# A change to a kernel

A Trainium2 kernel in Tile for eight cores. Each change is traced through the code before it is run; then its result is given, and at the end why.

## The inputs

From the reference program:

~~~python
kernel_name = 'mk_adaln_d1_jaxref_r8_cb75fe'
~~~

The reference program's inputs, by name, type and shape, before any split over the cores:

~~~text
L0_attn_hidden_states: bfloat16 [16, 256, 128]
L0_attn_in_proj_w: bfloat16 [128, 512]
L0_attn_conv_w: bfloat16 [256, 4]
L0_attn_conv_b: bfloat16 [256]
L0_attn_x_proj_w: bfloat16 [256, 96]
L0_attn_dt_proj_w: bfloat16 [64, 256]
L0_attn_dt_proj_b: bfloat16 [256]
L0_attn_dt_ln_w: bfloat16 [64]
L0_attn_b_ln_w: bfloat16 [16]
L0_attn_c_ln_w: bfloat16 [16]
L0_attn_A_log: bfloat16 [256, 16]
L0_attn_D_skip: bfloat16 [256]
L0_attn_out_proj_w: bfloat16 [256, 128]
L0_attn_input_ln_w: bfloat16 [128]
L0_attn_pre_moe_ln_w: bfloat16 [128]
L0_attn_gate_w: bfloat16 [128, 512]
L0_attn_up_w: bfloat16 [128, 512]
L0_attn_down_w: bfloat16 [512, 128]
L0_ffn_w1s: bfloat16 [128, 512]
L0_ffn_w2s: bfloat16 [128, 512]
L0_ffn_w3s: bfloat16 [512, 128]
L0_ffn_W1: bfloat16 [8, 128, 512]
L0_ffn_W2: bfloat16 [8, 128, 512]
L0_ffn_W3: bfloat16 [8, 512, 128]
L0_ffn_Wg: bfloat16 [128, 8]
L0_c: bfloat16 [16, 128]
L0_wmod: bfloat16 [128, 768]
~~~

## The kernel

This version passes the check below.

~~~python
import concourse.bass as bass
import concourse.tile as tile
from concourse import mybir
F32 = mybir.dt.float32
F32R = mybir.dt.float32r
F16 = mybir.dt.float16
BF16 = mybir.dt.bfloat16
AF = mybir.ActivationFunctionType
ALU = mybir.AluOpType
NB = 2
T = 256
P = 128
NS = 16
BIG = 1.0e36
LEAD = 6
def input_shard_spec():
    ax = ("core_a", "core_b", "hbm")
    return {
        "L0_attn_hidden_states": (ax, None, None),
        "L0_c": (ax, None),
    }
def kernel(tc, ins, outs):
    nc = tc.nc
    with tc.sbuf_pool(name="const", bufs=1) as cp, \
            tc.sbuf_pool(name="work", bufs=2) as wp, \
            tc.sbuf_pool(name="scan", bufs=3) as sp, \
            tc.psum_pool(name="pm", bufs=2) as pm, \
            tc.psum_pool(name="pd", bufs=2) as pd, \
            tc.psum_pool(name="pb", bufs=2) as pb, \
            tc.psum_pool(name="pacc", bufs=2) as pacc:
        body(tc, nc, ins, outs, cp, wp, sp, pm, pd, pb, pacc)
def body(tc, nc, ins, outs, cp, wp, sp, pm, pd, pb, pacc):
    V, S, G, PE, SY = nc.vector, nc.scalar, nc.gpsimd, nc.tensor, nc.sync
    A = lambda n: ins["L0_attn_" + n]
    Fi = lambda n: ins["L0_ffn_" + n]
    out = outs[0]
    LNEXP = "natural_log_exp_and_others"
    def ctile(shape, dt, name):
        return cp.tile(shape, dt, name=name)
    def mm(shape=None, dt=F32):
        return pm.tile(shape or [P, 512], dt, tag="mm", name="mm")
    col = lambda a: a.rearrange("(p o) -> p o", o=1)
    x_tok = wp.tile([P, NB, 2 * P], BF16, tag="x1", name="x_tok", bufs=1)
    stage = wp.tile([P, 4, 512], BF16, tag="act", name="stage", bufs=1)
    win, wg0, wu0 = stage[:, 0, :], stage[:, 1, :], stage[:, 2, :]
    wd0 = stage[:, 3, :].rearrange("p (c m) -> p c m", c=4)
    vecs = ctile([P, 8], BF16, "vecs")
    cT = ctile([P, NB], BF16, "cT")
    wmod = wp.tile([P, 768], BF16, tag="zt", name="wmod", bufs=1)
    cw = ctile([P, 2, 4], BF16, "cw")
    alog = ctile([P, 2, NS], BF16, "alog")
    xpw = ctile([P, 2, 96], BF16, "xpw")
    dtw0 = ctile([64, 256], BF16, "dtw0")
    brow0 = ctile([1, 256], BF16, "brow0")
    wout0 = ctile([P, 2, P], BF16, "wout0")
    wgate0 = ctile([P, 8], BF16, "wgate0")
    Wall = ctile([P, 9, 1536], BF16, "Wall")
    V.memset(vecs[:], 0.0)
    SY.dma_start(out=x_tok[:], in_=A("hidden_states")[:, :, :].rearrange("b (p j) h -> p b (j h)", j=2))
    S.dma_start(out=cT[:], in_=ins["L0_c"][:, :].rearrange("b d -> d b"))
    S.preload_act_table_set(LNEXP)
    SY.dma_start(out=wmod[:], in_=ins["L0_wmod"][:, :])
    SY.dma_start(out=win, in_=A("in_proj_w")[:, :])
    SY.dma_start(out=cw[:], in_=A("conv_w")[:, :].rearrange("(c p) k -> p c k", p=P))
    SY.dma_start(out=vecs[:, 0:1], in_=col(A("input_ln_w")[:]))
    SY.dma_start(out=alog[:], in_=A("A_log")[:, :].rearrange("(c p) n -> p c n", p=P))
    SY.dma_start(out=vecs[:, 5:7], in_=A("conv_b")[:].rearrange("(c p) -> p c", p=P))
    SY.dma_start(out=xpw[:], in_=A("x_proj_w")[:, :].rearrange("(c p) m -> p c m", p=P))
    SY.dma_start(out=vecs[0:64, 4:5], in_=col(A("dt_ln_w")[:]))
    SY.dma_start(out=vecs[64:80, 4:5], in_=col(A("b_ln_w")[:]))
    SY.dma_start(out=vecs[96:112, 4:5], in_=col(A("c_ln_w")[:]))
    SY.dma_start(out=dtw0[:], in_=A("dt_proj_w")[:, :])
    SY.dma_start(out=brow0[:, :], in_=A("dt_proj_b")[:].rearrange("(o f) -> o f", o=1))
    SY.dma_start(out=vecs[:, 2:4], in_=A("D_skip")[:].rearrange("(c p) -> p c", p=P))
    SY.dma_start(out=wout0[:], in_=A("out_proj_w")[:, :].rearrange("(c p) m -> p c m", p=P))
    SY.dma_start(out=vecs[:, 1:2], in_=col(A("pre_moe_ln_w")[:]))
    SY.dma_start(out=wg0, in_=A("gate_w")[:, :])
    SY.dma_start(out=wu0, in_=A("up_w")[:, :])
    SY.dma_start(out=wd0, in_=A("down_w")[:, :].rearrange("(c p) m -> p c m", p=P))
    SY.dma_start(out=wgate0[:], in_=Fi("Wg")[:, :])
    SY.dma_start(out=Wall[:, 8, 1024:1536].rearrange("p (c m) -> p c m", c=4), in_=Fi("w3s")[:, :].rearrange("(c p) m -> p c m", p=P))
    SY.dma_start(out=Wall[:, 8, 0:512], in_=Fi("w1s")[:, :])
    SY.dma_start(out=Wall[:, 8, 512:1024], in_=Fi("w2s")[:, :])
    SY.dma_start(out=Wall[:, 0:8, 0:512], in_=Fi("W1")[:, :, :].rearrange("e h i -> h e i"))
    SY.dma_start(out=Wall[:, 0:8, 512:1024], in_=Fi("W2")[:, :, :].rearrange("e h i -> h e i"))
    for e in range(8):
        SY.dma_start(out=Wall[:, e, 1024:1536].rearrange("p (c m) -> p c m", c=4),
                     in_=Fi("W3")[e, :, :].rearrange("(c p) m -> p c m", p=P))
    def diag(out_ap, in_ap, n):
        G.affine_select(out=out_ap, in_=in_ap, pattern=[[0, n], [-1, P]], compare_op=ALU.is_equal,
                        fill=0.0, base=0, channel_multiplier=1)
    def rsq(src, eps, name):
        l = wp.tile([P, T], F32, tag="rsl", name=name + "l")
        S.activation(out=l[:], in_=src, func=AF.Ln, bias=eps[:])
        r = wp.tile([P, T], F32, tag="rsr", name=name + "r")
        S.activation(out=r[:], in_=l[:], func=AF.Exp, scale=-0.5)
        return r
    recv = ctile([P, NB, 8, T], BF16, "recv")
    send = ctile([P, NB, T], BF16, "send")
    onesf = ctile([P, P], F32, "onesf")
    identb = ctile([P, P], BF16, "identb")
    cent32 = ctile([P, P], F32, "cent32")
    centb = ctile([P, P], BF16, "centb")
    epsln = ctile([P, 1], F32, "epsln")
    epsr = ctile([P, 1], F32, "epsr")
    meanr = ctile([P, P], F32R, "meanr")
    wmod32 = wp.tile([P, 768], F32, tag="PT", name="wmod32", bufs=2)
    identh = ctile([P, P], F16, "identh")
    onesr = ctile([P, T], F32R, "onesr")
    vec32 = ctile([P, 8], F32, "vec32")
    ncb = ctile([P, 2], F32, "ncb")
    lnw, premoe, catw = vec32[:, 0:1], vec32[:, 1:2], vec32[:, 4:5]
    mod = ctile([P, 6, NB], F32, "mod")
    Wk = ctile([P, 4, 256], F32R, "Wk")
    Wz = ctile([P, 256], F32R, "Wz")
    xw = ctile([P, 2, P], F32R, "xw")
    blk = ctile([P, P], F32R, "blk")
    dtw = ctile([P, 256], F32R, "dtw")
    brow = ctile([P, 256], F32R, "brow")
    aneg = ctile([P, 2, NS], F32, "aneg")
    dAs = [wp.tile([P, NS + 2, P], F32R, tag="dA%d" % c, name="dA", bufs=1) for c in range(2)]
    dD = ctile([P, 2, P], F32R, "dD")
    ones16 = ctile([P, P], F16, "ones16")
    sel = ctile([P, NS, P], F16, "sel")
    wout = ctile([P, 2, P], F32R, "wout")
    wg = ctile([P, 512], F32R, "wg")
    wu = ctile([P, 512], F32R, "wu")
    wd = ctile([P, 4, P], F32R, "wd")
    wgate = ctile([P, 8], F32, "wgate")
    identf = ctile([P, P], F32, "identf")
    tri = ctile([P, P], F16, "tri")
    iotaS = ctile([P, 768], F16, "iotaS")
    iota8 = ctile([P, 8], F32, "iota8")
    gbr = ctile([P, 2, P], F32, "gbr")
    it2 = ctile([P, 2, 8], F16, "it2")
    thr = ctile([P, 3], F32, "thr")
    ce = ctile([P, 8], F32, "ce")
    ones8 = ctile([P, 8], F32, "ones8")
    mhalf = ctile([P, 2], F32, "mhalf")
    sg = ctile([P, NB], F32, "sg")
    ec = ctile([P, NB], F32, "ec")
    sc = ctile([P, NB], F32, "sc")
    wgp = [ctile([P, 8], F32, "wgp%d" % b) for b in range(NB)]
    L0 = [ctile([P, 8], F32, "L0%d" % b) for b in range(NB)]
    hns = [ctile([P, T + 4], F32R, "hn%d" % b) for b in range(NB)]
    st = [dict() for _ in range(NB)]
    zeros = ctile([P, T], BF16, "zeros")
    keep = {}
    def warm(n):
        for _ in range(n):
            PE.matmul(keep["o"], lhsT=zeros[:, 0:P], rhs=zeros[:], start=keep["start"], stop=True, skip_group_check=True)
    def setup_first():
        V.memset(zeros[:], 0.0)
        keep.update(o=pacc.tile([P, T], F32, tag="yp", name="keep")[:], start=True)
        warm(8)
        G.memset(onesf[:], 1.0)
        G.affine_select(out=identb[:], in_=onesf[:], pattern=[[-1, P]], compare_op=ALU.is_equal, fill=0.0,
                        base=0, channel_multiplier=1)
        V.memset(epsln[:], 1e-5)
        V.memset(epsr[:], 1e-6)
        V.memset(meanr[:].bitcast(F32), 1.0 / P)
        V.memset(ones16[:], 1.0)
        for b in range(NB):
            V.memset(hns[b][:, 0:4].bitcast(F32), 0.0)
        V.tensor_scalar(out=cent32[:], in0=identb[:], scalar1=-1.0 / P, scalar2=None, op0=ALU.add)
        V.tensor_copy(out=centb[:], in_=cent32[:])
        G.tensor_copy(out=wmod32[:, 0:256], in_=wmod[:, 0:256])
        G.affine_select(out=sel[:], in_=ones16[:].unsqueeze(1).to_broadcast([P, NS, P]),
                        pattern=[[-1, NS], [0, P]], compare_op=ALU.is_equal, fill=0.0, base=-96,
                        channel_multiplier=1)
    def setup_mod():
        S.activation(out=ec[:], in_=cT[:], func=AF.Exp, scale=-1.0)
        S.activation(out=ec[:], in_=ec[:], func=AF.Ln, bias=1.0)
        S.activation(out=ec[:], in_=ec[:], func=AF.Exp, scale=-1.0)
        V.tensor_tensor(out=sc[:], in0=ec[:], in1=cT[:], op=ALU.mult)
    def mod_part(ks):
        pmod = mm([P, len(ks), NB])
        for i, k in enumerate(ks):
            PE.matmul(pmod[:, i, :], lhsT=wmod32[:, k * P:(k + 1) * P], rhs=sc[:], start=True, stop=True)
        yield
        for i, k in enumerate(ks):
            if k in (1, 4):
                V.tensor_scalar(out=mod[:, k, :], in0=pmod[:, i, :], scalar1=1.0, scalar2=None, op0=ALU.add)
            else:
                V.tensor_copy(out=mod[:, k, :], in_=pmod[:, i, :])
        yield
    def setup_wk():
        V.tensor_copy(out=vec32[:, 0:1], in_=vecs[:, 0:1])
        for h in range(2):
            if h:
                yield
            pw = pd.tile([P, 2, 256], F32, tag="pd", name="pw")
            for kk in range(2):
                for c in range(2):
                    PE.matmul(pw[:, kk, c * P:(c + 1) * P],
                              lhsT=cw[:, c, h * 2 + kk:h * 2 + kk + 1].to_broadcast([P, P]),
                              rhs=identb[:], start=True, stop=True)
            for kk in range(2):
                V.scalar_tensor_tensor(out=Wk[:, h * 2 + kk, :], in0=pw[:, kk, :], scalar=lnw, in1=win[:, 0:256],
                                       op0=ALU.mult, op1=ALU.mult)
        yield
        V.tensor_scalar(out=Wz[:], in0=win[:, 256:512], scalar1=lnw, scalar2=None, op0=ALU.mult)
    def setup_an():
        S.activation(out=aneg[:], in_=alog[:], func=AF.Exp)
        G.tensor_scalar(out=aneg[:], in0=aneg[:], scalar1=-1.0, scalar2=None, op0=ALU.mult)
        an2 = aneg[:].rearrange("p c n -> p (c n)")
        for i in range(0, 32, 8):
            diag(dAs[i // NS][:, i % NS:i % NS + 8, :], an2[:, i:i + 8].unsqueeze(2).to_broadcast([P, 8, P]), 8)
    def setup_b():
        V.memset(xw[:].bitcast(F32), 0.0)
        V.memset(dtw[:].bitcast(F32), 0.0)
        V.memset(brow[:].bitcast(F32), 0.0)
        V.memset(onesr[:].bitcast(F32), 1.0)
        V.memset(blk[:].bitcast(F32), 0.0)
        V.memset(blk[0:64, 0:64].bitcast(F32), 1.0 / 64)
        V.memset(blk[64:80, 64:80].bitcast(F32), 1.0 / 16)
        V.memset(blk[96:112, 96:112].bitcast(F32), 1.0 / 16)
        V.tensor_copy(out=vec32[:, 5:7], in_=vecs[:, 5:7])
        V.tensor_scalar(out=ncb[:], in0=vecs[:, 5:7], scalar1=-1.0, scalar2=None, op0=ALU.mult)
        V.tensor_copy(out=vec32[:, 4:5], in_=vecs[:, 4:5])
        V.tensor_copy(out=xw[:, :, 0:80], in_=xpw[:, :, 0:80])
        V.tensor_copy(out=xw[:, :, 96:112], in_=xpw[:, :, 80:96])
        V.tensor_copy(out=dtw[0:64, :], in_=dtw0[:])
        V.tensor_copy(out=brow[0:1, :], in_=brow0[:])
        V.tensor_copy(out=identh[:], in_=identb[:])
    def setup_late():
        V.tensor_copy(out=vec32[:, 1:4], in_=vecs[:, 1:4])
        diag(dD[:], vec32[:, 2:4].unsqueeze(2).to_broadcast([P, 2, P]), 2)
        V.tensor_copy(out=wout[:], in_=wout0[:])
        V.tensor_scalar(out=wg[:], in0=wg0, scalar1=premoe, scalar2=None, op0=ALU.mult)
        V.tensor_scalar(out=wu[:], in0=wu0, scalar1=premoe, scalar2=None, op0=ALU.mult)
        V.tensor_copy(out=wd[:], in_=wd0)
        V.tensor_copy(out=wgate[:], in_=wgate0[:])
        V.memset(ones8[:], 1.0)
        V.memset(mhalf[:], -0.5)
        yield
        yield from mod_part((2, 3, 4, 5))
        yield
        for k in (2, 5):
            V.tensor_scalar(out=sg[:], in0=mod[:, k, :], scalar1=0.0, scalar2=2.0, op0=ALU.is_ge, op1=ALU.mult)
            V.scalar_tensor_tensor(out=mod[:, k, :], in0=mod[:, k, :], scalar=-1.0, in1=mod[:, k, :], op0=ALU.mult, op1=ALU.max)
            V.tensor_scalar(out=mod[:, k, :], in0=mod[:, k, :], scalar1=0.25, scalar2=None, op0=ALU.max)
            V.scalar_tensor_tensor(out=mod[:, k, :], in0=sg[:], scalar=-1.0, in1=mod[:, k, :], op0=ALU.add, op1=ALU.mult)
        yield
        yield
        gws = []
        for b in range(NB):
            gw = wp.tile([P, 8], F32, tag="gw", name="gw")
            V.tensor_scalar(out=gw[:], in0=wgate[:], scalar1=mod[:, 4, b:b + 1], scalar2=None, op0=ALU.mult)
            gws.append(gw)
        yield
        pw = mm([P, 2, 2, 8])
        for b in range(NB):
            PE.matmul(pw[:, b, 0, :], lhsT=cent32[:], rhs=gws[b][:], start=True, stop=True)
            PE.matmul(pw[:, b, 1, :], lhsT=mod[:, 3, b:b + 1].to_broadcast([P, P]), rhs=wgate[:], start=True, stop=True)
        yield
        for b in range(NB):
            V.tensor_copy(out=wgp[b][:], in_=pw[:, b, 0, :])
            V.tensor_copy(out=L0[b][:], in_=pw[:, b, 1, :])
        yield
    def setup_pool():
        G.affine_select(out=identf[:], in_=onesf[:], pattern=[[-1, P]], compare_op=ALU.is_equal, fill=0.0,
                        base=0, channel_multiplier=1)
        G.affine_select(out=tri[:], in_=ones16[:], pattern=[[1, P]], compare_op=ALU.is_gt, fill=0.0,
                        base=0, channel_multiplier=-1)
        G.iota(iotaS[:, 0:512].rearrange("p (e r) -> p e r", e=8), pattern=[[256, 8], [1, 64]], base=0, channel_multiplier=0,
               allow_small_or_imprecise_dtypes=True)
        G.iota(iotaS[:, 512:768], pattern=[[1, 256]], base=512, channel_multiplier=0, allow_small_or_imprecise_dtypes=True)
        G.iota(it2[:], pattern=[[0, 2], [2, 8]], base=0, channel_multiplier=0, allow_small_or_imprecise_dtypes=True)
        G.iota(iota8[:], pattern=[[1, 8]], base=0, channel_multiplier=0, allow_small_or_imprecise_dtypes=True)
        G.iota(thr[:], pattern=[[64, 3]], base=64, channel_multiplier=0, allow_small_or_imprecise_dtypes=True)
        G.iota(ce[:], pattern=[[-64, 8]], base=448, channel_multiplier=0, allow_small_or_imprecise_dtypes=True)
    def pre_a(b):
        d = st[b]
        pt = mm([P, T])
        for j in range(2):
            PE.matmul(pt[:, j::2], lhsT=x_tok[:, b, j * P:(j + 1) * P], rhs=identb[:], start=True, stop=True)
        xT = ctile([P, T], BF16, "xT%d" % b)
        S.copy(out=xT[:], in_=pt[:])
        yield
        pxc = pb.tile([P, T], F32, tag="pb", name="pxc")
        PE.matmul(pxc[:], lhsT=centb[:], rhs=xT[:], start=True, stop=True)
        sq = wp.tile([P, T], F32R, tag="sq", name="sq")
        S.activation(out=sq[:], in_=pxc[:], func=AF.Square)
        yield
        pv = mm([P, T])
        PE.matmul(pv[:], lhsT=meanr[:], rhs=sq[:], start=True, stop=True)
        r = rsq(pv[:], epsln, "ln1")
        yield
        h0 = wp.tile([P, T], F32, tag="h0", name="h0")
        V.scalar_tensor_tensor(out=h0[:], in0=pxc[:], scalar=mod[:, 1, b:b + 1], in1=r[:], op0=ALU.mult, op1=ALU.mult)
        sq2 = wp.tile([P, T], F32R, tag="sq", name="sq2")
        S.activation(out=sq2[:], in_=h0[:], func=AF.Square, bias=mod[:, 0, b:b + 1])
        d["h0"] = h0
        yield
        pv2 = mm([P, T])
        PE.matmul(pv2[:], lhsT=meanr[:], rhs=sq2[:], start=True, stop=True)
        r2 = rsq(pv2[:], epsr, "rms1")
        yield
        hn = hns[b]
        V.scalar_tensor_tensor(out=hn[:, 4:T + 4], in0=h0[:], scalar=mod[:, 0, b:b + 1], in1=r2[:], op0=ALU.add, op1=ALU.mult)
        d.update(xT=xT, hn=hn)
        yield
    def make_hT(b):
        d = st[b]
        d["hT"] = ctile([P, T], F32, "hT%d" % b)
        G.tensor_scalar(out=d["hT"][:], in0=d["h0"][:], scalar1=mod[:, 0, b:b + 1], scalar2=None, op0=ALU.add)
    def in_proj(b):
        d = st[b]
        pxs = mm([P, 2, T]) if b else pd.tile([P, 2, T], F32, tag="pd", name="pxs")
        for c in range(2):
            for k in range(4):
                PE.matmul(pxs[:, c, :], lhsT=Wk[:, k, c * P:(c + 1) * P], rhs=d["hn"][:, k + 1:k + 1 + T],
                          start=(k == 0), stop=(k == 3))
        d["pxs"] = pxs
    def x_silu(b):
        d = st[b]
        xs = ctile([P, 2, T], F32R, "xs%d" % b)
        for c in range(2):
            S.activation(out=xs[:, c, :], in_=d["pxs"][:, c, :], func=AF.Silu, bias=vec32[:, 5 + c:6 + c])
        d["xs"] = xs
    def z_proj(b):
        pz = mm([P, 2, T]) if b else pd.tile([P, 2, T], F32, tag="pd", name="pz")
        for c in range(2):
            PE.matmul(pz[:, c, :], lhsT=Wz[:, c * P:(c + 1) * P], rhs=st[b]["hn"][:, 4:T + 4], start=True, stop=True)
        st[b]["pz"] = pz
    def z_silu(b):
        zs = ctile([P, 2, T], F32, "zs%d" % b)
        S.activation(out=zs[:], in_=st[b]["pz"][:], func=AF.Silu)
        st[b]["zs"] = zs
    def sigm(t):
        S.activation(out=t, in_=t, func=AF.Ln, bias=1.0)
        S.activation(out=t, in_=t, func=AF.Exp, scale=-1.0)
    def pre_b1():
        d = st[1]
        in_proj(1)
        xs = ctile([P, 2, T], F32R, "xs1")
        e = wp.tile([P, 2, T], F32, tag="sgg", name="ex")
        for c in range(2):
            S.activation(out=e[:, c, :], in_=d["pxs"][:, c, :], func=AF.Exp, scale=-1.0, bias=ncb[:, c:c + 1])
        yield
        yield
        sigm(e[:])
        yield
        yield
        yield
        for c in range(2):
            V.scalar_tensor_tensor(out=xs[:, c, :], in0=d["pxs"][:, c, :], scalar=vec32[:, 5 + c:6 + c], in1=e[:, c, :],
                                   op0=ALU.add, op1=ALU.mult)
        d["xs"] = xs
        yield
        x_proj(1)
        yield
        yield
    def pre_z1():
        d = st[1]
        z_proj(1)
        e = wp.tile([P, 2, T], F32, tag="sgg", name="ez")
        S.activation(out=e[:], in_=d["pz"][:], func=AF.Exp, scale=-1.0)
        yield
        yield
        sigm(e[:])
        yield
        yield
        yield
        zs = ctile([P, 2, T], F32, "zs1")
        V.tensor_tensor(out=zs[:], in0=d["pz"][:], in1=e[:], op=ALU.mult)
        d["zs"] = zs
        yield
    def x_proj(b):
        d = st[b]
        pp = pacc.tile([P, T], F32, tag="yp", name="pp")
        for c in range(2):
            PE.matmul(pp[:], lhsT=xw[:, c, :], rhs=d["xs"][:, c, :], start=(c == 0), stop=(c == 1))
        sq3 = wp.tile([P, T], F32R, tag="sq", name="sq3")
        S.activation(out=sq3[:], in_=pp[:], func=AF.Square)
        d.update(pp=pp, sq3=sq3)
    def pre_c(b):
        d = st[b]
        pv3 = mm([P, T])
        PE.matmul(pv3[:], lhsT=blk[:], rhs=d["sq3"][:], start=True, stop=True)
        r3 = rsq(pv3[:], epsr, "rms2")
        yield
        if b:
            yield
            yield
        pn = wp.tile([P, T], F32R, tag="pn", name="pn", bufs=1)
        V.scalar_tensor_tensor(out=pn[:], in0=d["pp"][:], scalar=catw, in1=r3[:], op0=ALU.mult, op1=ALU.mult)
        pnh = ctile([P, T], F16, "pnh%d" % b)
        V.tensor_copy(out=pnh[:], in_=pn[:])
        d["pnh"] = pnh
        dt = ctile([P, 2, T], F32R, "dt%d" % b)
        uT = ctile([P, 2, 2, P], F16, "uT%d" % b)
        d.update(dt=dt, uT=uT, dB={}, a={}, Cb={}, pn=pn)
        yield
    def pre_dt(b, cs):
        d = st[b]
        while "pn" not in d:
            yield
            yield
        pn, pnh, dt, uT = d["pn"], d["pnh"], d["dt"], d["uT"]
        for c in cs:
            pdt = mm([P, T])
            PE.matmul(pdt[:], lhsT=dtw[:, c * P:(c + 1) * P], rhs=pn[:], start=True, stop=False)
            PE.matmul(pdt[:], lhsT=brow[:, c * P:(c + 1) * P], rhs=onesr[:], start=False, stop=True)
            if c == 0:
                pbt = pm.tile([P, 2, P], F16, tag="mm", name="pbt")
                for j in range(2):
                    PE.transpose(pbt[:, j, :], pnh[:, j * P:(j + 1) * P], identh[:])
            sgd = wp.tile([P, T], F32, tag="sgd", name="sgd")
            S.activation(out=sgd[:], in_=pdt[:], func=AF.Abs)
            S.activation(out=sgd[:], in_=sgd[:], func=AF.Exp, scale=-1.0)
            S.activation(out=sgd[:], in_=sgd[:], func=AF.Ln, bias=1.0)
            yield
            if c == 0:
                BT = wp.tile([P, 2, NS], F16, tag="BT", name="BT")
                V.tensor_copy(out=BT[:], in_=pbt[:, :, 64:80])
                d["BT"] = BT
            yield
            yield
            u = wp.tile([P, T], F16, tag="u", name="u")
            V.scalar_tensor_tensor(out=dt[:, c, :], in0=pdt[:], scalar=0.0, in1=sgd[:], op0=ALU.max, op1=ALU.add)
            V.tensor_tensor(out=u[:], in0=dt[:, c, :], in1=d["xs"][:, c, :], op=ALU.mult)
            V.memset(dt[:, c, 0:1].bitcast(F32), BIG)
            yield
            put = pm.tile([P, 2, P], F16, tag="mm", name="put")
            for j in range(2):
                PE.transpose(put[:, j, :], u[:, j * P:(j + 1) * P], identh[:])
            S.copy(out=uT[:, :, c, :], in_=put[:])
            d["ready"] = c
            yield
            yield
    def build_dB(b, i):
        d = st[b]
        q, j = divmod(i, 2)
        t = sp.tile([P, 4, P], F16, tag="dB", bufs=12, name="dB")
        col = d["BT"][:, j, q * 4:(q + 1) * 4].unsqueeze(2).to_broadcast([P, 4, P])
        diag(t[:], col, 4)
        d["dB"][q, j] = t
    def front(b, u):
        d = st[b]
        c, q = divmod(u, 8)
        pa = pd.tile([P, 2, T], F32, tag="pd", name="pa")
        for i in range(2):
            PE.matmul(pa[:, i, :], lhsT=dAs[c][:, q * 2 + i, :], rhs=d["dt"][:, c, :], start=True, stop=True)
        a = sp.tile([P, 2 * T], F32, tag="a", bufs=LEAD + 2, name="a")
        S.activation(out=a[:], in_=pa[:].rearrange("p n t -> p (n t)"), func=AF.Exp)
        d["a"][u] = a
        if c == 0:
            pc = pd.tile([P, 2, T], F32, tag="pd", name="pc")
            for i in range(2):
                PE.matmul(pc[:, i, :], lhsT=sel[:, q * 2 + i, :], rhs=d["pnh"][:], start=True, stop=True)
            Cb = sp.tile([P, 2, T], F16, tag="Cb", bufs=9, name="Cb")
            S.copy(out=Cb[:], in_=pc[:])
            d["Cb"][q] = Cb
    def drive(b, u):
        d = st[b]
        c, q = divmod(u, 8)
        pbb = pb.tile([P, 2, T], F32, tag="pb", name="pbb")
        for j in range(2):
            PE.matmul(pbb[:, :, j * P:(j + 1) * P], lhsT=d["uT"][:, j, c, :],
                      rhs=d["dB"][q // 2, j][:, (q % 2) * 2:(q % 2) * 2 + 2, :], start=True, stop=True)
        d["pbb", u] = pbb
    def scan(b, u):
        d = st[b]
        q = u % 8
        hs = sp.tile([P, 2 * T], F16, tag="hs", bufs=4, name="hs")
        V.tensor_tensor_scan(out=hs[:], data0=d["a"][u][:], data1=d["pbb", u][:].rearrange("p n t -> p (n t)"), initial=0.0,
                             op0=ALU.mult, op1=ALU.add)
        hc = sp.tile([P, 2, T], F16, tag="hc", bufs=3, name="hc")
        eng = V if (u == 15 and b == 1) or (b == 0 and u % 4 == 3) else G
        eng.tensor_tensor(out=hc[:], in0=hs[:].rearrange("p (n t) -> p n t", n=2), in1=d["Cb"][q][:], op=ALU.mult)
        d["hc", u] = hc
    def collect(b, u):
        d = st[b]
        c, q = divmod(u, 8)
        if u == 0:
            d["yp"] = pacc.tile([P, 2, T], F32, tag="yp", name="yp")
            d["y2"] = ctile([P, 2, T], F32R, "y2%d" % b)
        yp, hc = d["yp"], d["hc", u]
        if q == 0:
            PE.matmul(yp[:, c, :], lhsT=dD[:, c, :], rhs=d["xs"][:, c, :], start=True, stop=False, skip_group_check=True)
        for i in range(2):
            PE.matmul(yp[:, c, :], lhsT=identh[:], rhs=hc[:, i, :], start=False, stop=(q == 7 and i == 1), skip_group_check=True)
    def gate(b, c):
        d = st[b]
        V.tensor_tensor(out=d["y2"][:, c, :], in0=d["yp"][:, c, :], in1=d["zs"][:, c, :], op=ALU.mult)
    def ff(b):
        d = st[b]
        fh = d["yp"][:, 0, :]
        ft = d["yp"][:, 1, :].rearrange("p (j h) -> p j h", j=2)
        d["fh"] = fh
        def acc(o, l, r, start=False, stop=False):
            PE.matmul(o, lhsT=l, rhs=r, start=start, stop=stop, skip_group_check=True)
        fpool, ftag = (pb, "pb") if b else (pm, "mm")
        def bank(shape):
            return fpool.tile(shape, F32, tag=ftag, name="fbank")
        def hot(n):
            if b:
                warm(n)
        acc(fh, identf[:], d["hT"][:])
        yield
        y2 = d["y2"]
        for c in range(2):
            acc(fh, wout[:, c, :], y2[:, c, :])
        sq = wp.tile([P, T], F32R, tag="sq", name="sq")
        S.activation(out=sq[:], in_=fh, func=AF.Square)
        hot(2)
        yield
        yield
        pv = bank([P, T])
        PE.matmul(pv[:], lhsT=meanr[:], rhs=sq[:], start=True, stop=True)
        r = rsq(pv[:], epsr, "rms3")
        hot(5)
        yield
        hn = wp.tile([P, T], F32R, tag="hn2", name="hn2", bufs=1)
        V.tensor_tensor(out=hn[:], in0=fh, in1=r[:], op=ALU.mult)
        act = wp.tile([P, 4, T], F32R, tag="act", name="act", bufs=1)
        yield
        def ffn(w):
            res = []
            for q in range(2):
                pg = mm([P, 2, T]) if b and w is wu and q == 0 else bank([P, 2, T])
                for i in range(2):
                    k = q * 2 + i
                    PE.matmul(pg[:, i, :], lhsT=w[:, k * P:(k + 1) * P], rhs=hn[:], start=True, stop=True)
                res.append(pg)
            return res
        S.preload_act_table_set("silu_and_others")
        pgs = ffn(wg)
        sgs = []
        for q in range(2):
            sgg = wp.tile([P, 2, T], F32, tag="sgg", name="sgg")
            S.activation(out=sgg[:], in_=pgs[q][:], func=AF.Silu)
            sgs.append(sgg)
        S.preload_act_table_set("gelu_and_others" if b else LNEXP)
        hot(2)
        yield
        yield
        pus = ffn(wu)
        yield
        for q in range(2):
            V.tensor_tensor(out=act[:, q * 2:q * 2 + 2, :], in0=pus[q][:], in1=sgs[q][:], op=ALU.mult)
        yield
        for k in range(4):
            acc(fh, wd[:, k, :], act[:, k, :])
        yield
        x1 = wp.tile([P, T], F32, tag="x1", name="x1", bufs=1)
        V.scalar_tensor_tensor(out=x1[:], in0=fh, scalar=mod[:, 2, b:b + 1], in1=d["xT"][:], op0=ALU.mult, op1=ALU.add)
        yield
        pl = bank([P, 2, 8])
        for j in range(2):
            acc(ft[:, j, :], x1[:, j::2], identf[:], start=(j == 0))
        for j in range(2):
            PE.matmul(pl[:, j, :], lhsT=x1[:, j::2], rhs=wgp[b][:], start=True, stop=True)
        yield
        bs = wp.tile([P, 2, 6], F32, tag="bs", name="bs")
        ba = wp.tile([P, 2, 2], F32, tag="ba", name="ba")
        for j in range(2):
            V.bn_stats(out=bs[:, j, :], in_=ft[:, j, :])
        for j in range(2):
            V.bn_aggr(out=ba[:, j, :], in_=bs[:, j, :])
        ve = wp.tile([P, 2], F32, tag="ve", name="ve")
        V.tensor_scalar(out=ve[:], in0=ba[:, :, 1], scalar1=1e-5, scalar2=None, op0=ALU.add)
        r2 = wp.tile([P, 2], F32, tag="r2", name="r2")
        G.tensor_tensor(out=r2[:], in0=ve[:], in1=mhalf[:], op=ALU.pow)
        yield
        yield
        lg = wp.tile([P, 2, 8], F32, tag="lg", name="lg")
        mx = wp.tile([P, 2, 8], F32, tag="mx", name="mx")
        ix = wp.tile([P, 2, 8], mybir.dt.uint32, tag="ix", name="ix")
        xh = wp.tile([P, 2, P], F16, tag="xh", name="xh")
        for j in range(2):
            V.scalar_tensor_tensor(out=lg[:, j, :], in0=pl[:, j, :], scalar=r2[:, j:j + 1], in1=L0[b][:],
                                   op0=ALU.mult, op1=ALU.add)
        for j in range(2):
            V.max(out=mx[:, j, :], in_=lg[:, j, :])
        for j in range(2):
            V.max_index(out=ix[:, j, :], in_max=mx[:, j, :], in_values=lg[:, j, :])
        oh = wp.tile([P, 2, 8], F16, tag="oh", name="oh")
        V.tensor_tensor(out=oh[:], in0=iota8[:].unsqueeze(1).to_broadcast([P, 2, 8]), in1=ix[:, :, 0:1].to_broadcast([P, 2, 8]),
                        op=ALU.is_equal)
        for j in range(2):
            V.tensor_scalar(out=xh[:, j, :], in0=ft[:, j, :], scalar1=ba[:, j, 0:1], scalar2=r2[:, j:j + 1],
                            op0=ALU.subtract, op1=ALU.mult)
        ixf = wp.tile([P, 2, 1], F32, tag="ixf", name="ixf")
        V.tensor_copy(out=ixf[:], in_=ix[:, :, 0:1])
        d.update(xh=xh, acc=acc, ft=ft)
        yield
        pr = bank([P, 3, 8])
        acc(pr[:, 0:2, :], ones16[:], it2[:], start=True)
        acc(pr[:, 0:2, :], tri[:], oh[:])
        acc(pr[:, 1, :], ones16[:], oh[:, 0, :], stop=True)
        acc(pr[:, 2, :], ones16[:], oh[:, 0, :], start=True)
        acc(pr[:, 2, :], ones16[:], oh[:, 1, :], stop=True)
        yield
        t1 = wp.tile([P, 2, 8], F32, tag="t1", name="t1")
        ph = wp.tile([P, 2, 1], F32, tag="ph", name="ph")
        Pm = wp.tile([P, 2, 768], F16, tag="Pm", name="Pm")
        for j in range(2):
            V.scalar_tensor_tensor(out=t1[:, j, :], in0=pr[:, j, :], scalar=1.0, in1=oh[:, j, :], op0=ALU.mult, op1=ALU.mult,
                                   accum_out=ph[:, j, :])
        gtt = wp.tile([P, 8, 3], F32, tag="gtt", name="gtt")
        V.tensor_tensor(out=gtt[:], in0=pr[:, 2, :].unsqueeze(2).to_broadcast([P, 8, 3]),
                        in1=thr[:].unsqueeze(1).to_broadcast([P, 8, 3]), op=ALU.is_gt)
        for j in range(2):
            V.tensor_scalar(out=Pm[:, j, 0:512], in0=iotaS[:, 0:512], scalar1=ph[:, j, :], scalar2=None, op0=ALU.is_equal)
        d.update(Pm=Pm)
        yield
        nbk = wp.tile([P, 8, 1], F32, tag="nbk", name="nbk")
        V.tensor_reduce(out=nbk[:], in_=gtt[:], axis=mybir.AxisListType.X, op=ALU.add)
        nb2 = nbk[:].rearrange("p e o -> p (e o)")
        rk = wp.tile([P, 2, 1], F32, tag="rk", name="rk")
        V.scalar_tensor_tensor(out=rk[:], in0=ixf[:], scalar=-256.0, in1=ph[:], op0=ALU.mult, op1=ALU.add)
        t3 = wp.tile([P, 2, 1], F32, tag="t3", name="t3")
        V.scalar_tensor_tensor(out=t3[:], in0=ixf[:], scalar=-192.0, in1=ph[:], op0=ALU.mult, op1=ALU.add)
        inc = wp.tile([P, 8], F32, tag="inc", name="inc")
        V.tensor_tensor_scan(out=inc[:], data0=ones8[:], data1=nb2, initial=0.0, op0=ALU.mult, op1=ALU.add)
        dl = wp.tile([P, 8], F32, tag="dl", name="dl")
        V.tensor_tensor(out=dl[:], in0=inc[:], in1=nb2, op=ALU.subtract)
        le = wp.tile([P, 3, 8], F32, tag="le", name="le")
        V.tensor_tensor(out=le[:], in0=inc[:].unsqueeze(1).to_broadcast([P, 3, 8]),
                        in1=iota8[:, 0:3].unsqueeze(2).to_broadcast([P, 3, 8]), op=ALU.is_le)
        yield
        V.scalar_tensor_tensor(out=dl[:], in0=dl[:], scalar=64.0, in1=ce[:], op0=ALU.mult, op1=ALU.add)
        ef = wp.tile([P, 3], F32, tag="ef", name="ef")
        V.tensor_reduce(out=ef[:].unsqueeze(2), in_=le[:], axis=mybir.AxisListType.X, op=ALU.add)
        t2 = wp.tile([P, 2, 8], F32, tag="t2", name="t2")
        V.tensor_tensor(out=t2[:], in0=oh[:], in1=dl[:].unsqueeze(1).to_broadcast([P, 2, 8]), op=ALU.mult)
        ei = wp.tile([P, 3], mybir.dt.int32, tag="ei", name="ei")
        V.tensor_scalar(out=ei[:], in0=ef[:], scalar1=7.0, scalar2=None, op0=ALU.min)
        dd = wp.tile([P, 2, 1], F32, tag="dd", name="dd")
        V.tensor_reduce(out=dd[:], in_=t2[:], axis=mybir.AxisListType.X, op=ALU.add)
        V.scalar_tensor_tensor(out=dd[:], in0=rk[:], scalar=64.0, in1=dd[:], op0=ALU.is_ge, op1=ALU.mult)
        pos = wp.tile([P, 2, 1], F32, tag="pos", name="pos")
        V.tensor_tensor(out=pos[:], in0=t3[:], in1=dd[:], op=ALU.add)
        for j in range(2):
            V.tensor_scalar(out=Pm[:, j, 512:768], in0=iotaS[:, 512:768], scalar1=pos[:, j, :], scalar2=None, op0=ALU.is_equal)
        d.update(Po=1, ei=ei)
        yield
    def moe_shared(b):
        d = st[b]
        acc, ft, xh = d["acc"], d["ft"], d["xh"]
        g2, sb, gb = mod[:, 4, b:b + 1], mod[:, 3, b:b + 1], mod[:, 5, b:b + 1]
        spool, stag = (pb, "pb") if b else (pd, "pd")
        def sbank(shape):
            return spool.tile(shape, F32, tag=stag, name="sbank")
        pxt = sbank([P, T])
        for j in range(2):
            PE.matmul(pxt[:, j * P:(j + 1) * P], lhsT=xh[:, j, :], rhs=identh[:], start=True, stop=True)
        h2 = wp.tile([P, T], F16, tag="h2", name="h2", bufs=1)
        S.activation(out=h2[:], in_=pxt[:], func=AF.Identity, scale=g2, bias=sb)
        if b == 0:
            pgb = sbank([P, 2, P])
            for i in range(2):
                PE.matmul(pgb[:, i, :], lhsT=mod[:, 5, i:i + 1].to_broadcast([P, P]), rhs=identf[:], start=True, stop=True)
            S.activation(out=gbr[:], in_=pgb[:], func=AF.Copy)
        yield
        yield
        gs = wp.tile([P, 4, T], BF16, tag="gs", name="gs", bufs=1)
        for q in range(2):
            p1 = sbank([P, 2, T])
            for i in range(2):
                k = (q * 2 + i) * P
                PE.matmul(p1[:, i, :], lhsT=Wall[:, 8, k:k + P], rhs=h2[:], start=True, stop=True)
            ge = wp.tile([P, 2, T], F16, tag="ge", name="ge")
            S.activation(out=ge[:], in_=p1[:], func=AF.Gelu)
            p2 = sbank([P, 2, T])
            for i in range(2):
                k = 512 + (q * 2 + i) * P
                PE.matmul(p2[:, i, :], lhsT=Wall[:, 8, k:k + P], rhs=h2[:], start=True, stop=True)
            yield
            V.tensor_tensor(out=gs[:, q * 2:q * 2 + 2, :], in0=p2[:], in1=ge[:], op=ALU.mult)
            yield
        pzs = sbank([P, T])
        for k in range(4):
            PE.matmul(pzs[:], lhsT=Wall[:, 8, 1024 + k * P:1024 + (k + 1) * P], rhs=gs[:, k, :], start=(k == 0), stop=(k == 3))
        zsT = wp.tile([P, T], F16, tag="zsT", name="zsT", bufs=1)
        S.activation(out=zsT[:], in_=pzs[:], func=AF.Copy, scale=gb)
        yield
        yield
        for j in range(2):
            acc(ft[:, j, :], zsT[:, j * P:(j + 1) * P], identh[:])
        yield
        yield
    def moe_permute(b):
        d = st[b]
        while "Pm" not in d:
            yield
            yield
        xh, Pm = d["xh"], d["Pm"]
        g2, sb = mod[:, 4, b:b + 1], mod[:, 3, b:b + 1]
        xs = wp.tile([P, 704], F16, tag="xsl", name="xsl", bufs=2)
        d["xs2"] = xs
        def part(lo, hi):
            ps = pb.tile([P, hi - lo], F32, tag="pb", name="ps") if b else mm([P, hi - lo])
            for j in range(2):
                PE.matmul(ps[:], lhsT=xh[:, j, :], rhs=Pm[:, j, lo:hi], start=(j == 0), stop=(j == 1))
            S.activation(out=xs[:, lo:hi], in_=ps[:], func=AF.Identity, scale=g2, bias=sb)
        for h in range(2):
            part(h * 256, h * 256 + 256)
        yield
        yield
        while "Po" not in d:
            yield
            yield
        _, eid = nc.values_load_multi_w_load_instructions(
            d["ei"][0:1, :], engines=[mybir.EngineType.SP], min_val=0, max_val=7,
            skip_runtime_bounds_check_because="the count of experts is clamped to 7 when it is written")
        d["Wo"] = wp.tile([P, 3, 1536], BF16, tag="dA%d" % b, name="Wo", bufs=1)
        for i in range(3):
            SY.dma_start(out=d["Wo"][:, i:i + 1, :], in_=Wall[:, bass.ds(eid[i], 1), :])
        part(512, 704)
        yield
        yield
    def moe_experts(b):
        d = st[b]
        acc, ft, Pm, xs = d["acc"], d["ft"], d["Pm"], d["xs2"]
        PT = wp.tile([P, 6, T], F16, tag="PT", name="PT", bufs=2)
        z = wp.tile([P, 6, P], F16, tag="z", name="z", bufs=2)
        gus, pks, ges, ups = {}, {}, {}, {}
        NE = 11
        def wsl(e, W, k):
            o = W * 512 + k * P
            return Wall[:, e, o:o + P] if e < 8 else d["Wo"][:, e - 8, o:o + P]
        def copy(o, i):
            if "aside" in keep:
                S.activation(out=o, in_=i, func=AF.Copy)
            else:
                V.tensor_copy(out=o, in_=i)
        def zbank():
            if "zp" not in keep:
                keep["zp"] = mm([P, 2, 2, P])
            return keep["zp"][:, b, :, :]
        def third(e):
            h = e % 2 * 64
            for k in range(4):
                PE.matmul(zbank()[h:h + 64, e // 2 % 2, :], lhsT=gus[e][:, k, :], rhs=wsl(e, 2, k), start=(k == 0), stop=(k == 3),
                          skip_group_check=True)
        def gate_out(e):
            s0 = e // 4 * 2
            gbb = gbr[:, b, :].unsqueeze(1)
            if e == 10:
                V.tensor_tensor(out=z[:, 4, :], in0=zbank()[:, 0, :], in1=gbr[:, b, :], op=ALU.mult)
                V.tensor_tensor(out=z[0:64, 5, :], in0=zbank()[0:64, 1, :], in1=gbr[0:64, b, :], op=ALU.mult)
            else:
                V.tensor_tensor(out=z[:, s0:s0 + 2, :], in0=zbank(), in1=gbb.to_broadcast([P, 2, P]), op=ALU.mult)
        def back(e):
            for s in ((4, 5) if e == 10 else (e // 4 * 2, e // 4 * 2 + 1)):
                n = 64 if s == 5 else P
                for j in range(2):
                    acc(ft[:, j, :], PT[0:n, s, j * P:(j + 1) * P], z[0:n, s, :], stop=(s == 5 and j == 1))
        def finish(e):
            gus[e] = wp.tile([P, 4, 64], F16, tag="gu", name="gu", bufs=4)
            if e in ups:
                G.tensor_tensor(out=gus[e][:], in0=ups[e][:], in1=ges[e][:], op=ALU.mult)
            else:
                V.tensor_tensor(out=gus[e][:], in0=pks[e][:, 1, :, :], in1=ges[e][:], op=ALU.mult)
        ppt = None
        for e in range(NE):
            xe = xs[:, e * 64:(e + 1) * 64]
            pool, tag = (pb, "pb") if b and ("live" in keep or e % 4 >= 2) else (pd, "pd")
            pk = pool.tile([P, 2, 4, 64], F32, tag=tag, name="pk")
            for m in range(2):
                for k in range(4):
                    PE.matmul(pk[:, m, k, :], lhsT=wsl(e, m, k), rhs=xe, start=True, stop=True)
            ge = wp.tile([P, 4, 64], F16, tag="ge2", name="ge2", bufs=4)
            S.activation(out=ge[:], in_=pk[:, 0, :, :], func=AF.Gelu)
            pks[e], ges[e] = pk, ge
            if "aside" in keep:
                ups[e] = wp.tile([P, 4, 64], F16, tag="up", name="up", bufs=3)
                S.activation(out=ups[e][:], in_=pk[:, 1, :, :], func=AF.Copy)
            if e >= 2:
                third(e - 2)
            if e in (2, 6):
                h = e // 4
                ppt = mm([P, 3, T], F16)
                for s in range(3):
                    for j in range(2):
                        PE.transpose(ppt[:, s, j * P:(j + 1) * P], Pm[:, j, (h * 3 + s) * P:(h * 3 + s + 1) * P], identh[:])
            if e == 7:
                back(3)
            yield
            if e >= 1:
                finish(e - 1)
            if e in (5, 9):
                gate_out(e - 2)
            if e in (2, 6):
                copy(PT[:, h * 3:h * 3 + 3, :], ppt[:])
            yield
        third(9)
        yield
        finish(10)
        yield
        back(7)
        third(10)
        yield
        gate_out(10)
        yield
        back(10)
        yield
        V.tensor_copy(out=send[:, b, :], in_=ft.rearrange("p j h -> p (j h)"))
        yield
    def chain(*gens):
        for g in gens:
            yield from g
    def take(g, n=1):
        for _ in range(n):
            keep["odd", id(g)] = not keep.get(("odd", id(g)), False)
            if next(g, 0) == 0:
                return False
        return True
    with tc.manual_schedule(engines={mybir.EngineType.Activation, mybir.EngineType.PE, mybir.EngineType.DVE, mybir.EngineType.Pool}):
        setup_first()
        p0, p1, wk, late = pre_a(0), pre_a(1), setup_wk(), setup_late()
        take(p0)
        take(p1)
        warm(1)
        take(p0)
        take(p1)
        setup_mod()
        warm(1)
        take(p0)
        warm(2)
        for _ in mod_part((0, 1)):
            pass
        take(p1)
        setup_an()
        take(p0)
        take(p1)
        take(wk)
        warm(2)
        take(p0)
        take(wk)
        take(p1)
        S.preload_act_table_set("silu_and_others")
        warm(3)
        take(p0)
        in_proj(0)
        take(wk)
        take(p1)
        G.tensor_copy(out=wmod32[:, 256:768], in_=wmod[:, 256:768])
        make_hT(0)
        make_hT(1)
        setup_pool()
        setup_b()
        x_silu(0)
        z_proj(0)
        warm(2)
        z_silu(0)
        x_proj(0)
        S.preload_act_table_set(LNEXP)
        take(late)
        c0 = chain(pre_c(0), pre_dt(0, (0,)))
        take(c0)
        take(late)
        take(c0)
        warm(1)
        take(late)
        take(c0, 2)
        for i in range(8):
            build_dB(0, i)
        take(c0, 2)
        take(c0)
        front(0, 0)
        drive(0, 0)
        take(c0)
        front(0, 1)
        nf, nb = 2, 0
        first = chain(pre_b1(), pre_c(1), pre_dt(1, (0,)))
        others = chain(pre_dt(0, (1,)), pre_z1(), pre_dt(1, (1,)), late)
        ff0 = ff(0)
        m0 = None
        def can_front():
            return nf < min(32, g + LEAD + 1) and st[nf // 16].get("ready", -1) >= nf % 16 // 8
        def fill():
            nonlocal m0
            if g < 16:
                if g >= 1:
                    take(first)
                take(others)
                return
            if g == 16:
                for _ in first:
                    pass
                for _ in others:
                    pass
                return
            take(ff0)
            if nf == 32 and "xh" in st[0]:
                if m0 is None:
                    S.preload_act_table_set("gelu_and_others")
                    m0 = chain(moe_shared(0), moe_permute(0), moe_experts(0))
                take(m0)
        for g in range(32):
            if g + 1 < 32:
                drive(*divmod(g + 1, 16))
            early = nf - g < 4
            if early and can_front():
                front(*divmod(nf, 16))
                nf += 1
            if not early:
                fill()
                if can_front():
                    front(*divmod(nf, 16))
                    nf += 1
            if g >= 2 and g != 17:
                collect(*divmod(g - 2, 16))
            if g == 16:
                collect(0, 15)
            if g in (11, 27):
                if g == 27:
                    f1 = ff(1)
                take(f1 if g == 27 else ff0)
            if early:
                fill()
            scan(*divmod(g, 16))
            if g in (9, 25):
                gate(g // 16, 0)
            if g == 16:
                gate(0, 1)
            while "BT" in st[1] and nb < min(8, (g - 8) * 2):
                build_dB(1, nb)
                nb += 1
            fill()
            if nf % 16 >= 8 and can_front():
                front(*divmod(nf, 16))
                nf += 1
        collect(1, 14)
        collect(1, 15)
        gate(1, 1)
        keep.update(o=st[0]["fh"], start=False)
        for _ in ff0:
            pass
        S.preload_act_table_set(LNEXP)
        if m0 is None:
            m0 = chain(moe_shared(0), moe_permute(0), moe_experts(0))
        if keep.get(("odd", id(m0))):
            take(m0)
        keep["aside"] = True
        take(f1, 8)
        take(m0, 2)
        take(f1, 2)
        take(m0, 2)
        take(f1, 2)
        take(m0, 2)
        take(f1, 2)
        s1, p1, e1 = moe_shared(1), moe_permute(1), moe_experts(1)
        take(f1)
        take(s1, 2)
        take(m0, 2)
        take(f1)
        take(p1, 2)
        take(s1)
        while take(f1):
            pass
        del keep["aside"]
        take(s1)
        keep["live"] = True
        def pair():
            if "live" in keep and not take(m0, 2):
                del keep["live"]
        pair()
        take(e1, 2)
        pair()
        while take(p1, 2):
            pass
        while take(e1, 2):
            pair()
            take(s1)
        while take(s1):
            pass
    with tc.collective(replica_groups=[list(range(8))], shared_outs=[recv[:]], sems=2) as cc:
        for b in range(NB):
            cc.remote_dma_broadcast_einops(recv[:, b, :, :], send[:, b, :], remote_sem=cc.sems[b], repeat="R p f -> S p R f")
        for b in range(NB):
            cc.wait_inc(cc.sems[b], 16, acquire=[recv[:, b, :, :]])
            SY.dma_start(out=out[:, :, :].rearrange("(r b) (p j) h -> b p r (j h)", b=NB, j=2)[b], in_=recv[:, b, :, :])
~~~

## The check

Each version is built for the chip and then run in the instruction-level simulator with its race detector on. The run must end, and the outputs must be finite and agree with the reference within bounds. A version can fail by a data race, a semaphore race, a deadlock, NaN or inf, wrong values, a read of memory that it has not written, or a refusal by the build. The simulator fills memory that was never written with NaN and refuses most reads of bytes that still belong to an earlier tile. Tile gives a tile its slot at its first write; tiles of one tag take their slots in the order in which the code first writes them, while other ready work may be reordered; a deadlock over slots is found when the kernel is built. The race detector takes semaphore waits and drains, with what follows from them, as order. Queue order serves between TensorE's matmuls and transposes, except in the row-tile case below; on another engine it does not order a compute instruction's write after an earlier compute instruction's read, whatever the distance. It also counts as data races, when nothing orders them, two engines on one PSUM bank and 32-partition quadrant, reads included; two matmuls from different row tiles of one tiling mode into one bank and quadrant; and two Pool instructions in which different Q7 cores both read or both write the same 16 partitions, the cores being counted from each operand's start partition. A wait on an engine's compute instruction covers its earlier compute instructions. Most reads of SBUF or PSUM bytes last written under another tensor's name are refused, padding included.

## Change 1, to the kernel above

~~~diff
--- before.py
+++ after.py
@@ -131,7 +131,7 @@
     tri = ctile([P, P], F16, "tri")
     iotaS = ctile([P, 768], F16, "iotaS")
     iota8 = ctile([P, 8], F32, "iota8")
-    gbr = ctile([P, 2, P], F32, "gbr")
+    gbr = ctile([P, P], F32, "gbr")
     it2 = ctile([P, 2, 8], F16, "it2")
     thr = ctile([P, 3], F32, "thr")
     ce = ctile([P, 8], F32, "ce")
@@ -651,9 +651,8 @@
         h2 = wp.tile([P, T], F16, tag="h2", name="h2", bufs=1)
         S.activation(out=h2[:], in_=pxt[:], func=AF.Identity, scale=g2, bias=sb)
         if b == 0:
-            pgb = sbank([P, 2, P])
-            for i in range(2):
-                PE.matmul(pgb[:, i, :], lhsT=mod[:, 5, i:i + 1].to_broadcast([P, P]), rhs=identf[:], start=True, stop=True)
+            pgb = sbank([P, P])
+            PE.matmul(pgb[:], lhsT=mod[:, 5, 1:2].to_broadcast([P, P]), rhs=identf[:], start=True, stop=True)
             S.activation(out=gbr[:], in_=pgb[:], func=AF.Copy)
         yield
         yield
@@ -730,28 +729,48 @@
                 V.tensor_copy(out=o, in_=i)
         def zbank():
             if "zp" not in keep:
-                keep["zp"] = mm([P, 2, 2, P])
-            return keep["zp"][:, b, :, :]
+                keep["zp"] = mm([P, 2, 256])
+            return keep["zp"][:, b, :]
+        def swapped(e):
+            return b == 1 and e >= 8
         def third(e):
-            h = e % 2 * 64
+            if swapped(e):
+                h, o = e % 2 * 64, e // 2 % 2 * P
+                for k in range(4):
+                    PE.matmul(zbank()[h:h + 64, o:o + P], lhsT=gus[e][:, k, :], rhs=wsl(e, 2, k), start=(k == 0), stop=(k == 3),
+                              skip_group_check=True)
+                return
+            o = e % 4 * 64
             for k in range(4):
-                PE.matmul(zbank()[h:h + 64, e // 2 % 2, :], lhsT=gus[e][:, k, :], rhs=wsl(e, 2, k), start=(k == 0), stop=(k == 3),
+                PE.matmul(zbank()[:, o:o + 64], lhsT=wsl(e, 2, k), rhs=gus[e][:, k, :], start=(k == 0), stop=(k == 3),
                           skip_group_check=True)
+            if e in (3, 7, 10):
+                n = e % 4 * 64 + 64
+                d["zt"] = sp.tile([P, 2 * T], F16, tag="hs", bufs=4, name="zt")
+                S.activation(out=d["zt"][:, 0:n], in_=zbank()[:, 0:n], func=AF.Copy, scale=mod[:, 5, b:b + 1])
+        def slots(e):
+            return [(s, min(P, 704 - s * P)) for s in range(e // 4 * 2, e // 4 * 2 + 2)]
+        def flip(e):
+            if not swapped(e):
+                d["pz"] = mm([P, 2, P], F16)
+                for s, n in slots(e):
+                    PE.transpose(d["pz"][0:n, s % 2, :], d["zt"][:, s % 2 * P:s % 2 * P + n], identh[:])
         def gate_out(e):
-            s0 = e // 4 * 2
-            gbb = gbr[:, b, :].unsqueeze(1)
-            if e == 10:
-                V.tensor_tensor(out=z[:, 4, :], in0=zbank()[:, 0, :], in1=gbr[:, b, :], op=ALU.mult)
-                V.tensor_tensor(out=z[0:64, 5, :], in0=zbank()[0:64, 1, :], in1=gbr[0:64, b, :], op=ALU.mult)
-            else:
-                V.tensor_tensor(out=z[:, s0:s0 + 2, :], in0=zbank(), in1=gbb.to_broadcast([P, 2, P]), op=ALU.mult)
+            if e != 10:
+                s0 = e // 4 * 2
+                copy(z[:, s0:s0 + 2, :], d["pz"][:])
+                return
+            for s, n in slots(e):
+                if swapped(e):
+                    V.tensor_tensor(out=z[0:n, s, :], in0=zbank()[0:n, s % 2 * P:s % 2 * P + P], in1=gbr[0:n, :], op=ALU.mult)
+                else:
+                    V.tensor_copy(out=z[0:n, s, :], in_=d["pz"][0:n, s % 2, :])
         def back(e):
-            for s in ((4, 5) if e == 10 else (e // 4 * 2, e // 4 * 2 + 1)):
-                n = 64 if s == 5 else P
+            for s, n in slots(e):
                 for j in range(2):
                     acc(ft[:, j, :], PT[0:n, s, j * P:(j + 1) * P], z[0:n, s, :], stop=(s == 5 and j == 1))
         def finish(e):
-            gus[e] = wp.tile([P, 4, 64], F16, tag="gu", name="gu", bufs=4)
+            gus[e] = wp.tile([P, 4, 64], F16, tag="gu", name="gu", bufs=5)
             if e in ups:
                 G.tensor_tensor(out=gus[e][:], in0=ups[e][:], in1=ges[e][:], op=ALU.mult)
             else:
@@ -768,25 +787,30 @@
             S.activation(out=ge[:], in_=pk[:, 0, :, :], func=AF.Gelu)
             pks[e], ges[e] = pk, ge
             if "aside" in keep:
-                ups[e] = wp.tile([P, 4, 64], F16, tag="up", name="up", bufs=3)
+                ups[e] = sp.tile([P, 4, 64], F16, tag="Cb", name="up", bufs=9)
                 S.activation(out=ups[e][:], in_=pk[:, 1, :, :], func=AF.Copy)
             if e >= 2:
                 third(e - 2)
             if e in (2, 6):
                 h = e // 4
-                ppt = mm([P, 3, T], F16)
+                ppt = pb.tile([P, 3, T], F16, tag="pb", name="ppt") if b == 0 and h == 0 else mm([P, 3, T], F16)
                 for s in range(3):
                     for j in range(2):
                         PE.transpose(ppt[:, s, j * P:(j + 1) * P], Pm[:, j, (h * 3 + s) * P:(h * 3 + s + 1) * P], identh[:])
+            if e in (6, 10):
+                flip(e - 3)
             if e == 7:
                 back(3)
             yield
             if e >= 1:
                 finish(e - 1)
-            if e in (5, 9):
-                gate_out(e - 2)
+            if e in (6, 10):
+                gate_out(e - 3)
             if e in (2, 6):
-                copy(PT[:, h * 3:h * 3 + 3, :], ppt[:])
+                if h == 0:
+                    V.tensor_copy(out=PT[:, 0:3, :], in_=ppt[:])
+                else:
+                    copy(PT[:, 3:6, :], ppt[:])
             yield
         third(9)
         yield
@@ -794,6 +818,9 @@
         yield
         back(7)
         third(10)
+        yield
+        yield
+        flip(10)
         yield
         gate_out(10)
         yield
@@ -938,11 +965,15 @@
         if keep.get(("odd", id(m0))):
             take(m0)
         keep["aside"] = True
-        take(f1, 8)
-        take(m0, 2)
+        take(f1, 7)
+        take(m0, 3)
+        take(f1)
+        take(m0)
         take(f1, 2)
         take(m0, 2)
-        take(f1, 2)
+        take(f1)
+        take(m0, 2)
+        take(f1)
         take(m0, 2)
         take(f1, 2)
         s1, p1, e1 = moe_shared(1), moe_permute(1), moe_experts(1)
@@ -951,18 +982,17 @@
         take(m0, 2)
         take(f1)
         take(p1, 2)
-        take(s1)
+        take(m0, 2)
         while take(f1):
             pass
         del keep["aside"]
-        take(s1)
+        take(s1, 2)
         keep["live"] = True
         def pair():
             if "live" in keep and not take(m0, 2):
                 del keep["live"]
         pair()
         take(e1, 2)
-        pair()
         while take(p1, 2):
             pass
         while take(e1, 2):
~~~

### Trace

1. Hunks in order.
 - `gbr` shrinks from [P, 2, P] to [P, P] F32.
 - `moe_shared(0)`: `pgb` becomes [P, P], filled by one matmul from `mod[:, 5, 1:2]`.
 - `zbank` is viewed [P, 2, 256], still one "mm" bank. `third` gains a swapped form (b=1, e>=8) and a new form with [h, token] output, plus a ScalarE copy into `zt` (tag "hs").
 - New `slots` and `flip`; `flip` takes an F16 `pz` from "mm". `gate_out` and `back` are rewritten. "gu" goes from 4 to 5 bufs.
 - `ups` moves to tag "Cb". `ppt` goes to "pb" only for b=0, h=0. `flip(e-3)` is added at e in (6,10). `gate_out` moves from (5,9) to (6,10). The PT copy is split by h.
 - The tail gets two yields and `flip(10)`.
 - The driver's `take` calls are reshuffled and one `pair()` is dropped.

2. `gbr`. The matmul has lhsT `mod[:, 5, 1:2].to_broadcast([P, P])` and rhs `identf`, so each output row is the gate of b=1 over h. Is it used for b=0 anywhere? The only reader is `in1=gbr[0:n, :]` under `if swapped(e)`, and `return b == 1 and e >= 8` limits that to b=1. Shape and meaning agree.

3. `third`, new form. lhsT is `wsl(e,2,k)` [128 i, 128 h], rhs is `gus[e][:, k, :]` [128 i, 64]; the output is [128 h, 64] at `o = e % 4 * 64`. For e=0, o=0; for e=3, o=192; for e=4, o=0 again. Is e=3's result safe from e=4's overwrite? `zt` is copied inside `third(3)`, and e=4 is issued later with a tracked dependency. Does `start` clear another open group? The four matmuls of one `third` are issued together with start at k=0 and stop at k=3, so no group stays open across another `third`. The Trainium skill's PSUM page says first_mm clears bits and not data, so finished columns of the bank survive.

4. `zt` and gate. n is 256 at e=3 and e=7, and 192 at e=10. `scale=mod[:, 5, b:b + 1]` is per partition, and partitions are h here, as they should be. For b=1, e=10 returns early, so no `zt` is made, and `flip` skips it as well. In `slots(10)`, s=4 has n=128 and s=5 has min(128, 704-640)=64, so `zt[:, 128:192]` was written. The reads `d["pz"][0:n, ...]` match the transposes' rows. `slots(3)` and `slots(7)` give n=128 twice, so `d["pz"][:]` is fully written.

5. Swapped form. e=8 writes rows 0-63, cols 0-127; e=9 rows 64-127, cols 0-127; e=10 rows 0-63, cols 128-255. `gate_out(10)` reads exactly 128 rows of the first and 64 of the second. This closes.

6. SBUF tags. "up" as [P,4,64] F16 is 512 B inside the 1024 B "Cb" slots, and its old 3 x 512 B disappear. "gu" adds 512 B and `gbr` frees 512 B. `zt` is 1024 B, the size of `hs`. Space goes down.

7. "mm" slots. `tc.psum_pool(name="pm", bufs=2)` gives tag "mm" two slots, one bank each. Who holds them during `moe_experts(0)`?
 - `keep["zp"] = mm([P, 2, 256])` is first written by `third(0)` at e=2. Its later accesses run through `third(10)` of b=1 and the swapped `gate_out(10)`, so `zp` keeps one slot to nearly the end of the kernel.
 - That leaves one slot for every other "mm" tile.

8. First trips for b=0. At e=2, `ppt` is taken from "pb", so "mm" holds only `zp` from this generator, and the PT copy is `V.tensor_copy(out=PT[:, 0:3, :], in_=ppt[:])`. At e=3, 4 and 5 no new "mm" tile appears; `third(3)` at e=5 makes `zt`.

9. Middle trip, e=6. PE order in the first half is: the pk matmuls, `third(4)` into `zp`, then `ppt = ... else mm([P, 3, T], F16)`. With h=1 the "pb" condition is false, so `ppt` takes the second "mm" slot. Straight after comes `if e in (6, 10): flip(e - 3)`, that is `d["pz"] = mm([P, 2, P], F16)` and its transposes. This is a third "mm" tile while `zp` and `ppt` are both live. Its first write must wait until one of them is released.

10. Can `ppt` be released first? Its sole reader is `copy(PT[:, 3:6, :], ppt[:])` in the second half of e=6. Before it in that half stand `finish(5)` and `gate_out(3)`, which runs `copy(z[:, s0:s0 + 2, :], d["pz"][:])`. Both calls go through the same `copy`, with no yield between, so `"aside" in keep` has one value for both and they land on one engine: ScalarE if set, VectorE if not. On that engine the order is z copy, then PT copy.
 - The z copy waits for the transposes into `pz`.
 - Those transposes wait for a slot, hence for the PT copy (or the end of `zp`).
 - The PT copy stands behind the z copy in the same queue.
 This is a closed cycle.

11. Could another order break it? `tc.manual_schedule` names Activation, PE, DVE and Pool, so these engines keep the code's order, and the skill's pages describe ScalarE and VectorE queues as strict FIFO. Freeing `zp` instead needs `third(5)` and later matmuls, which stand behind the blocked transposes on PE. The cycle does not depend on the driver's `take` counts, because ppt and pz are written in one half-step and read in the next, in fixed order. For b=1 at e=6 the same three tiles meet again.

12. Did the earlier version have this? There `gate_out` read `zbank()` directly, and `ppt` was the only "mm" tile beside `zp`. The third tile is new with `flip`.

13. Remaining places. At e=10, `flip(7)` adds only `pz` to `zp`, two slots, which fits. In the tail `flip(10)` for b=0 comes after `gate_out(7)` has read the previous pz. `back(3)` at e=7 follows the z copy and PT[:, 0:3]; `back(7)` uses PT[:, 3:6] and z slots 2-3, written at e=6 and e=10. The gated value is applied once per path. The reshuffled `take` counts change only interleaving; the second `pair()` is removed, but the `while take(e1, 2): pair()` loop goes on advancing `m0`, which starts well ahead.

14. Weighing. Values, shapes and operand legality trace through cleanly. The one serious finding is the slot cycle at e=6, in which three "mm" tiles share two slots and the release sits behind the consumer of the waiting tile. It holds on every schedule that keeps the engines' code order, and such a cycle would be met while the kernel is built, before any value is computed. The forecast is a deadlock.

Verdict before the run: it deadlocks (chance of passing: 8 in 100).

### Result

The version deadlocked.

~~~text
concourse.bass_interp.DeadlockException: Deadlock detected!
Tile mm_1548 (needed by I-1549, InstMatmult from kernel.py::757) is waiting for a slot of tag 'mm' (without tag= or offset=, a tile's tag is its name) of pool 'pm' (bufs=2); all of that tag's slots are held by mm_1390, mm_1541.
If the tiles on a line above must be live at the same time, raise bufs= for their tag or give some of them another tag.
Core 0, ins I-1550, InstMatmult from kernel.py::757 deadlocked waiting for instruction I-1549, InstMatmult from kernel.py::757 to start in instruction I-1550
Core 0, ins I-1553, InstActivation from kernel.py::727 deadlocked waiting for instruction I-1550, InstMatmult from kernel.py::757 to complete in instruction I-1553
Core 0, ins I-1553, InstActivation from kernel.py::727 deadlocked waiting for instruction I-1549, InstMatmult from kernel.py::757 to complete in instruction I-1553
Core 0, ins I-1554, InstActivation from kernel.py::727 deadlocked waiting for instruction I-1553, InstActivation from kernel.py::727 to start in instruction I-1554
Core 0, ins I-1583, InstMatmult from kernel.py::664 deadlocked waiting for instruction I-1550, InstMatmult from kernel.py::757 to start in instruction I-1583
Core 0, ins I-1584, InstMatmult from kernel.py::664 deadlocked waiting for instruction I-1583, InstMatmult from kernel.py::664 to start in instruction I-1584
Core 0, ins I-1586, InstActivation from kernel.py::666 deadlocked waiting for instruction I-1583, InstMatmult from kernel.py::664 to complete in instruction I-1586
Core 0, ins I-1586, InstActivation from kernel.py::666 deadlocked waiting for instruction I-1584, InstMatmult from kernel.py::664 to complete in instruction I-1586
Core 0, ins I-1586, InstActivation from kernel.py::666 deadlocked waiting for instruction I-1554, InstActivation from kernel.py::727 to start in instruction I-1586
Core 0, ins I-1588, InstMatmult from kernel.py::670 deadlocked waiting for instruction I-158
~~~

## Trying a fix

Steps 9 and 10 found this: mm_1548 is the `pz` of `flip(3)`, mm_1390 `zp` and mm_1541 `ppt`; I-1553 and I-1554 are the z and PT copies on ScalarE. The release must precede its waiter, so the PT copy goes before `gate_out(e - 3)`, for both values of `b`.

~~~diff
--- before.py
+++ after.py
@@ -805,6 +805,4 @@
             if e >= 1:
                 finish(e - 1)
-            if e in (6, 10):
-                gate_out(e - 3)
             if e in (2, 6):
                 if h == 0:
@@ -812,4 +810,6 @@
                 else:
                     copy(PT[:, 3:6, :], ppt[:])
+            if e in (6, 10):
+                gate_out(e - 3)
             yield
         third(9)
~~~

The PT copy needs only the `ppt` transposes, which PE issues before those of `pz`, so it frees the slot without the blocked work. Both halves of e=6 are taken together for each `b`, so nothing else stands between. No tile or byte is added. The remaining risk is a second slot wait in "pb", where `pk`, `ps` and the shared expert's banks meet; counting the `take` calls shows no cycle there. Chance of passing: 86 in 100.

The patched version passed the check.

The pass confirms that the PT copy, moved ahead of the z copy, breaks the cycle at e = 6, and that no second slot wait in "pb" stops the build; the patched version was not run on a chip. It cures the fault: the slot is freed by a copy that needs nothing from `pz`. It keeps all of the change; only the z copy loses its place ahead of the PT copy. The same lines serve `b` = 1, so no other place needs mending.

## Why change 1 failed

The deciding rule is the message's: a tile's first write waits while all slots of its tag are held. The read that frees a slot must therefore not stand, on an engine that keeps its order, behind a reader of the waiting tile. `tc.manual_schedule` keeps the code's order here. Before the change `gate_out` read `zbank()` directly, so the PT copy stood behind no reader of a waiting tile. The build stopped, so no program existed.

The trace in hindsight. Steps 9 and 10 decided it. The message settles step 10's choice of engine: the blocked copies are InstActivation, so "aside" was set.

Two false statements, both in step 13. The first: "`back(7)` uses PT[:, 3:6]". `slots(7)` starts at 7 // 4 * 2 = 2, so it reads PT slots 2 and 3; slot 2 lies in PT[:, 0:3], copied at e = 2. The order still holds. The second: the `take` counts "change only interleaving". Between setting and deleting "aside" the driver now asks for 14 half-steps of `m0` instead of 8, and "aside" also chooses the engine of `copy` and whether `up` is made. The cycle closes on either engine.

Step 12 counts only this generator: `ff(1)` also takes one "mm" tile for `wu`. Step 13's "starts well ahead" is asserted without counting the driver's calls. The failing build did not test step 11's repeat for b = 1; the patched version reorders those copies too, and it passed.

To carry over. When a change adds a tile to a PSUM tag that already holds a long-lived one, count the live tiles at each trip against bufs, and check that the read which frees a slot is not queued behind a reader of the tile waiting for it.
